# A change to a kernel

A Trainium2 kernel in raw Bass for eight cores. Each change is traced through the code before it is run; then its result is given, and at the end why.

## The inputs

The reference program's inputs, by name, type and shape, before any split over the cores:

~~~text
x: float32 [2, 512, 128]
cond_1024: float32 [2, 128]
L0_cond_w_q: float32 [128, 128]
L0_cond_b_q: float32 [128]
L0_cond_w_k: float32 [128, 128]
L0_cond_b_k: float32 [128]
L0_cond_w_v: float32 [128, 128]
L0_cond_b_v: float32 [128]
L0_cond_w_o: float32 [128, 128]
L0_cond_b_o: float32 [128]
L0_cond_w_f1: float32 [128, 512]
L0_cond_b_f1: float32 [512]
L0_cond_w_f2: float32 [512, 128]
L0_cond_b_f2: float32 [128]
L0_cond_w_ada: float32 [128, 768]
L0_cond_b_ada: float32 [768]
L0_ffn_wqkv: float32 [2, 128, 1536]
L0_ffn_q_scale: float32 [2, 64]
L0_ffn_k_scale: float32 [2, 64]
L0_ffn_wo: float32 [2, 512, 128]
L0_ffn_ln_g: float32 [2, 128]
L0_ffn_ln_b: float32 [2, 128]
L0_ffn_w1: float32 [2, 128, 682]
L0_ffn_b1: float32 [2, 682]
L0_ffn_w2: float32 [2, 341, 128]
L0_ffn_b2: float32 [2, 128]
~~~

## The kernel

This version passes the check below. Parts that the changes do not touch are left out, as marked.

~~~python
import math
from contextlib import ExitStack
import concourse.bass as bass
from concourse import mybir
F32 = mybir.dt.float32
F16 = mybir.dt.float16
BF16 = mybir.dt.bfloat16
I32 = mybir.dt.int32
ALU = mybir.AluOpType
ACT = mybir.ActivationFunctionType
AXX = mybir.AxisListType.X
P = 128
CORES_PER_BATCH = 4
WARM = 14
WIN = 64
QK_SCALE = 8.0
HALO = 2 * (WIN + 2)
EPS = 1e-7
MAX_TANH = 0.99998998641967773438
MAX_ARTANH = 0.5 * math.log((1 + MAX_TANH) / (1 - MAX_TANH))
EXP_SCALE_BITS = 12
RSQRT_MAGIC = 0x5F1A3FF9
RSQRT_A1, RSQRT_B1 = -3.1810379028320312, 2.9611756801605225
RSQRT_A2, RSQRT_B2 = -0.677375078201294, 0.9602981805801392
SMALL_NORM = 1 / 32
SMALL_RATIO = math.atanh(SMALL_NORM) / SMALL_NORM
HEADS, LOCAL_DIM, LOCAL_HEADS, DIM, FF, DEPTH = 16, 64, 8, 128, 512, 2
INNER = LOCAL_DIM * LOCAL_HEADS
HID = int(DIM * 4 * 2 / 3)
HID_CHUNKS = [(c, min(P, HID - c)) for c in range(0, HID, P)]
NH = len(HID_CHUNKS)
GROUPS = HEADS // 4
FF_CHUNKS = FF // P
LOCAL_TILES = 2
WINDOWS = LOCAL_TILES * 2 - 1
QUERIES = WINDOWS * WIN
PACKS = {
# ... lines 38 to 45 left out
def adaln_ffn_kernel(nc, x, ada_pack, eye_pack, pre_pack, post_pack, local_pack, layer_pack, out):
    S, D = x.shape
    T = S // P
    TQ = LOCAL_TILES
    SQ = TQ * P
    H, HD, G = HEADS, D // HEADS, GROUPS
    FC = FF_CHUNKS
    LD, LH = LOCAL_DIM, LOCAL_HEADS
    PAIRS = LH // 2
    HC = HID_CHUNKS
    NW = WINDOWS
    QN = QUERIES
    beta = lambda a, b: math.exp(math.lgamma(a) + math.lgamma(b) - math.lgamma(a + b))
    RATIO = beta(HD / 2, 0.5) / beta(D / 2, 0.5)
    UNITS = [(g, 0, SQ) for g in range(G - 1)] + [(G - 1, t * P, P) for t in range(TQ)]
    NU = len(UNITS)
    NS = NU * T
    with ExitStack() as ctx:
        def sb(name, shape, dt=F32):
            return ctx.enter_context(nc.sbuf_tensor(name, shape, dt))
        bank = ctx.enter_context(nc.psum_tensor("bank", [P, 8, 512], F32))
        def bk(i, n=512, at=0):
            return bank[:, i, at:at + n]
        parts = {}
        def pack(name, key=None):
            fields = PACKS[name]
            room = sb(f"pack_{key or name}", [P, sum(n for _, n in fields)])
            at = 0
            for field, n in fields:
                parts[field if key is None else (field, key)] = room[:, at:at + n]
                at += n
            return room
        ada_room, eye_room, pre_room, post_room, local_room = (pack(n) for n in ("ada", "eye", "pre", "post", "local"))
        layer_room = [pack("layer", l) for l in range(DEPTH)]
        eye_f = parts["eye"]
        w_kvq, b_kvq = parts["w_kvq"], parts["b_kvq"]
        w_ada = parts["w_ada"]
        w_o, b_o = parts["w_o"], parts["b_o"]
        w_f1, b_f1, b_f2 = parts["w_f1"], parts["b_f1"], parts["b_f2"]
        w_f2 = parts["w_f2"].rearrange("p (c n) -> p c n", c=FC)
        rope = [parts[n].rearrange("p (k t) -> p k t", k=2) for n in ("rope_q", "rope_k")]
        scales = parts["scales"].rearrange("p (l k) -> p l k", l=DEPTH)
        gather = parts["gather"].rearrange("p (r m) -> p r m", r=PAIRS)
        spread = parts["spread"].rearrange("p (r m) -> p r m", r=PAIRS)
        pick = parts["pick"].rearrange("p (a n) -> p a n", a=2)
        masks = parts["masks"]
        shift = parts["shift"].rearrange("p (k m) -> p k m", k=3)
        wqkv = [parts["wqkv", l] for l in range(DEPTH)]
        wqk_half = [parts["wqk_half", l] for l in range(DEPTH)]
        wo = [parts["wo", l].rearrange("p (c n) -> p c n", n=D) for l in range(DEPTH)]
        w1 = [parts["w1", l] for l in range(DEPTH)]
        w2 = [parts["w2", l].rearrange("p (c n) -> p c n", n=D) for l in range(DEPTH)]
        b1 = [parts["b1", l].rearrange("p (k c) -> p k c", k=2) for l in range(DEPTH)]
        ln = [parts["ln", l] for l in range(DEPTH)]
        b2 = [parts["b2", l] for l in range(DEPTH)]
        eye_h = sb("eye_h", [P, P], F16)
        eye_b = sb("eye_b", [P, P], BF16)
        mask_b = sb("mask_b", [P, NW, P], BF16)
        ones_col = sb("ones_col", [P, 1])
        warm = sb("warm", [P, P], F16)
        room = sb("room", [P, 9 * 1024])
        def carve(at, pattern, dt=F32, **sizes):
            n = math.prod(sizes.values()) // (4 // mybir.dt.size(dt))
            a = room[:, at[0]:at[0] + n]
            at[0] += n
            return (a if dt == F32 else a.bitcast(dt)).rearrange(f"p ({pattern}) -> p {pattern}", **sizes)
        in_attention, in_layers = [0], [0]
        x_in = sb("x_in", [P, T, D])
        cond_rep = sb("cond_rep", [P, P])
        ada_col = sb("ada_col", [P, 2])
        ada_row = sb("ada_row", [P, 4, D])
        bn6 = sb("bn6", [P, T, 12])
        mean_var = sb("mean_var", [P, T, 2])
        sml = sb("sml", [P, 32, T])
        n_heads = (2 * T + TQ) * H
        n_all = 2 * T + TQ
        root = sb("root", [P, 3, n_heads + n_all])
        xn = sb("xn", [P, T, D])
        hT = sb("hT", [P, S])
        hT_sq = sb("hT_sq", [P, S])
        u_kv = carve(in_attention, "t i h d", t=T, i=2, h=H, d=HD)
        u_q = carve(in_attention, "t h d", t=TQ, h=H, d=HD)
        u_sq = carve(in_attention, "t n", t=T, n=3 * D)
        norm2 = sb("norm2", [P, n_heads + n_all])
        factor = sb("factor", [P, n_heads + n_all])
        k_f = carve(in_attention, "t h d", t=T, h=H, d=HD)
        q_f = carve(in_attention, "t h d", t=TQ, h=H, d=HD)
        k_split = carve(in_attention, "t h i d", F16, t=T, h=H, i=4, d=HD)
        q_split = carve(in_attention, "t h i d", F16, t=TQ, h=H, i=4, d=HD)
        v_aug = sb("v_aug", [P, T, H, 32])
        k_T = sb("k_T", [P, G, S], F16)
        q_pad = sb("q_pad", [P, G, 4, SQ], F16)
        probs = carve(in_attention, "r i n", r=3, i=2, n=512)
        o_raw = sb("o_raw", [P, 2, SQ])
        den_r = sb("den_r", [P, TQ, 4])
        o_tok = sb("o_tok", [P, TQ, H, HD])
        o_T = sb("o_T", [P, SQ])
        a_sb = sb("a_sb", [P, TQ, D])
        w_sb = sb("w_sb", [P, TQ, D])
        junk = sb("junk", [P, 8, D], BF16)
        junk_act = sb("junk_act", [P, 4, D], BF16)
        x_mid = sb("x_mid", [P, TQ, D])
        z_T = sb("z_T", [P, FC, SQ])
        z_sq = sb("z_sq", [P, FC, SQ])
        x_layer = sb("x_layer", [P, DEPTH + 1, TQ, D])
        x_between = sb("x_between", [P, DEPTH, TQ, D])
        hs_T = sb("hs_T", [P, SQ])
        rope_l = [[sb(f"rope_{n}{l}", [P, 2, m]) for n, m in (("q", QN), ("k", SQ))] for l in range(DEPTH)]
        q_terms = carve(in_layers, "r i t", r=PAIRS, i=2, t=QN)
        k_terms = carve(in_layers, "r i t", r=PAIRS, i=2, t=SQ)
        q_sq = carve(in_layers, "r t", r=PAIRS, t=QN)
        k_sq = carve(in_layers, "r t", r=PAIRS, t=SQ)
        k_rot = carve(in_layers, "r t", r=PAIRS, t=SQ)
        qk_norm = sb("qk_norm", [P, 2 * WIN])
        qk_inv = sb("qk_inv", [P, 2 * WIN])
        q_inv = sb("q_inv", [P, NW * PAIRS])
        v_loc = sb("v_loc", [P, NW, LH, LD + 1])
        q_loc = sb("q_loc", [P, PAIRS, QN])
        k_loc = sb("k_loc", [P, PAIRS, SQ])
        less_max = sb("less_max", [P, NW, PAIRS])
        less_logit = sb("less_logit", [P, NW, PAIRS])
        p_loc = sb("p_loc", [P, NW, PAIRS, P])
        pT_loc = sb("pT_loc", [P, NW, PAIRS, P])
        o_den = sb("o_den", [P, NW, PAIRS])
        o_loc = sb("o_loc", [P, NW, PAIRS, LD])
        oT_loc = sb("oT_loc", [P, TQ, 2, 2, P])
        gate_T = sb("gate_T", [P, NH, SQ])
        names = """warm_s x_in_s ada_in eye_in pre_in post_in local_in layer_in_0 layer_in_1 out_s eyes zero_s
        cond_rep_s ada_mm ada_s dve_step ln_num ln_den xn_s xT_mm hT_s hsq_s hn_mm cut_s ucut_s u_pool qkv_mm u_s usq_s head_s v_s kq_f_s high_s split_s late_split_s
        qT_mm kT_mm qT_act qT_dve kT_act kT_dve scores_mm probs_s pv_mm oraw_s oturn_mm otok_s oT_mm oT_s wo_mm asq_s gated_s tanh_in tanh_s a_s
        h2_s h2T_mm h2T_s z_mm z_s zsq_s zn_mm z2_mm x_s rope_s
        lT_mm lT_act lT_dve lk_mm lq_mm lv_mm lksq_s lqsq_s lkterms_s lqterms_s lkrot_s lqrot_s lkn_mm lqn_mm lqkinv_s lkb_mm lkeys_s lpick_mm lqinv_s lv_s lvmid_s
        ls_mm lmax_s lp_s lpT_mm lpT_act lpT_dve lpv_mm lo_s loT_mm loT_s lwo_mm lx1_s lsh_mm lhn_s lhT_mm lhT_act lhT_dve lg_mm la_mm lgate_s lff_s lf2_mm""".split()
        q = {n: ctx.enter_context(nc.semaphore(n)) for n in names}
        ADA, ROW, XT, NORMS = 7, 0, (6, 1), 7
        QKV = (2, 3, 4, 5)
        IDLE = 5
        KT, QT = (0, 2, 4, 5), (6, 7)
        TURN, HEADS_T = 6, 5
        WO, H2T, Z, ZN, Z2 = 7, 4, (0, 1, 2, 3), (6, 7), (4, 5)
        of_tile = [range(4 * t, 4 * t + 4) for t in range(TQ)]
        each = lambda i: [of_tile[t][i] for t in range(TQ)]
        L_HS = (7, 5)
        L_K, L_Q = (0, 1, 2, 3), (4, 6, 5, 7)
        L_KN, L_V, L_KB, L_QI = 0, (1, 2), (4, 5, 6, 7), 3
        W_S, W_PT, W_PV, W_OT = (0, 1, 2), (4, 5, 6), (0, 1, 2), (4, 5, 6)
        W_WO = (W_OT[0], W_OT[2])
        F_GATE, F_HID, F_UP, F_OUT, F_HT = each(0), each(1), each(2), each(2), each(3)
        Q_ACT = ((0, 3), (1, 3), (0, 2))
        def turned_f16(b):
            return bk(b, G * P // 2).bitcast(F16).rearrange("p (g t) -> p g t", g=G)
        def twice(a):
            return a.rearrange("p t h d -> p (t h) d").unsqueeze(2).to_broadcast([P, a.shape[1] * H, 2, HD])
        def four(a):
            return a.rearrange("p t h i d -> p (t h) i d")
        block = ctx.enter_context(nc.Block())
        @block.sync
        def _(sp):
            sp.dma_start(x_in[:, :, :], x.rearrange("(t p) d -> p t d", p=P)).then_inc(q["x_in_s"], 16)
            sp.dma_start(ada_room[:, :], ada_pack).then_inc(q["ada_in"], 16)
            sp.dma_start(eye_room[:, :], eye_pack).then_inc(q["eye_in"], 16)
            sp.dma_start(pre_room[:, :], pre_pack).then_inc(q["pre_in"], 16)
            sp.dma_start(post_room[:, :], post_pack).then_inc(q["post_in"], 16)
            sp.dma_start(local_room[:, :], local_pack).then_inc(q["local_in"], 16)
            for l in range(DEPTH):
                sp.dma_start(layer_room[l][:, :], layer_pack[l]).then_inc(q[f"layer_in_{l}"], 16)
            for t in range(TQ):
                sp.wait_ge(q["x_s"], DEPTH * TQ + t + 1)
                sp.dma_start(out[t * P:(t + 1) * P, :], x_layer[:, DEPTH, t, :]).then_inc(q["out_s"], 16)
            sp.wait_ge(q["out_s"], 16 * TQ)
        @block.gpsimd
        def _(pool):
            pool_v = nc.gpsimd
            pool_v.memset(q_pad[:, :, :, :].rearrange("p g j t -> p (g j t)").bitcast(I32), 0).then_inc(q["zero_s"], 1)
            pool_v.memset(v_aug[:, :, :, :], 0.0).then_inc(q["zero_s"], 1)
            pool.wait_ge(q["zero_s"], 2)
            pool_v.memset(v_aug[:, :, :, HD:HD + 1], RATIO).then_inc(q["zero_s"], 1)
            pool_v.memset(oT_loc[:, 0, :, :, :], 0.0).then_inc(q["zero_s"], 1)
            pool_v.memset(v_loc[:, :, :, LD:LD + 1], 1.0).then_inc(q["zero_s"], 1)
            pool.wait_ge(q["ada_in"], 16)
            pool_v.tensor_copy(cond_rep[:, :], parts["cond"].to_broadcast([P, P])).then_inc(q["cond_rep_s"], 1)
            pool.wait_ge(q["eye_in"], 16)
            pool_v.tensor_copy(eye_h[:, :], eye_f).then_inc(q["eyes"], 1)
            pool_v.tensor_copy(eye_b[:, :], eye_f).then_inc(q["eyes"], 1)
            pool.wait_ge(q["pre_in"], 16)
            for t in range(TQ, T):
                pool.wait_ge(q["ucut_s"], t - TQ + 1)
                to = u_kv[:, t, :, :, :].rearrange("p i h d -> p (i h d)")
                pool_v.tensor_tensor(to, to, b_kvq[:, 0:2 * D], ALU.add).then_inc(q["u_pool"], 1)
            pool.wait_ge(q["zero_s"], 3)
            pool.wait_ge(q["head_s"], 1)
            kv_f = factor[:, 0:2 * T * H].rearrange("p (t i h) -> p t i h", t=T, i=2)
            for t in range(T):
                pool_v.tensor_tensor(v_aug[:, t, :, 0:HD], u_kv[:, t, 1, :, :],
                                     kv_f[:, t, 1, :].unsqueeze(2).to_broadcast([P, H, HD]), ALU.mult).then_inc(q["v_s"], 1)
            pool.wait_ge(q["high_s"], 3)
            ks = four(k_split[:, T // 2:])
            pool_v.tensor_tensor(ks[:, :, 1:4:2, :], twice(k_f[:, T // 2:]), ks[:, :, 0:3:2, :], ALU.subtract).then_inc(q["late_split_s"], 1)
            pool.wait_ge(q["local_in"], 16)
            for l in range(DEPTH):
                for x in range(2):
                    for k in range(2):
                        pool_v.tensor_scalar(rope_l[l][x][:, k, :], rope[x][:, k, :], scales[:, l, 2 * x + k:2 * x + k + 1], None,
                                             ALU.mult).then_inc(q["rope_s"], 1)
            for l in range(DEPTH):
                for r in range(PAIRS):
                    pool.wait_ge(q["lkterms_s"], l * PAIRS + r + 1)
                    pool_v.tensor_tensor(k_rot[:, r, :], k_terms[:, r, 0, :], k_terms[:, r, 1, :], ALU.add).then_inc(q["lkrot_s"], 1)
                for r in range(PAIRS):
                    pool.wait_ge(q["lqterms_s"], l * PAIRS + r + 1)
                    pool_v.tensor_tensor(q_loc[:, r, :], q_terms[:, r, 0, :], q_terms[:, r, 1, :], ALU.add).then_inc(q["lqrot_s"], 1)
                for t in range(TQ):
                    half = slice(WIN, P) if t == 0 else slice(0, WIN)
                    pool.wait_ge(q["lqrot_s"], (l + 1) * PAIRS)
                    pool.wait_ge(q["lv_s"], l * TQ + t + 1)
                    pool_v.tensor_copy(v_loc[half, 1, :, 0:LD], v_loc[half, 2 * t, :, 0:LD]).then_inc(q["lvmid_s"], 1)
        @block.tensor
        def _(pe):
            mm, tr = nc.tensor.matmul, nc.tensor.transpose
            def stay_awake(spare, n):
                for _ in range(n):
                    mm(bk(spare), warm[:, :], warm[:, :].unsqueeze(1).to_broadcast([P, 4, P]), start=True, stop=True)
            pe.wait_ge(q["warm_s"], 1)
            stay_awake(QKV[0], WARM)
            pe.wait_ge(q["ada_in"], 16)
            for k in range(2):
                last = mm(bank[:, ADA, k:k + 1], w_ada[:, k * D:(k + 1) * D], parts["cond"], start=True, stop=True)
            last.then_inc(q["ada_mm"], 1)
            pe.wait_ge(q["cond_rep_s"], 1)
            mm(bk(ROW), cond_rep[:, :], w_ada[:, 2 * D:6 * D], start=True, stop=True).then_inc(q["ada_mm"], 1)
            stay_awake(QKV[0], 6)
            pe.wait_ge(q["eye_in"], 16)
            for t in range(T):
                pe.wait_ge(q["xn_s"], t + 1)
                tr(bank[:, XT[t // 2], t % 2 * P:(t % 2 + 1) * P], xn[:, t, :], eye_f).then_inc(q["xT_mm"], 1)
            pe.wait_ge(q["pre_in"], 16)
            def project_in(t):
                pe.wait_ge(q["hT_s"], t // 2 + 1)
                n = 3 * D if t < TQ else 2 * D
                mm(bk(QKV[t], n), hT[:, t * P:(t + 1) * P], w_kvq[:, 0:n], start=True, stop=True).then_inc(q["qkv_mm"], 1)
            project_in(0)
            for i, half in enumerate((1, 0)):
                pe.wait_ge(q["hsq_s"], i + 1)
                for t in range(half * T // 2, (half + 1) * T // 2):
                    last = mm(bank[:, NORMS, 16 + t:17 + t], hT_sq[:, t * P:(t + 1) * P], ones_col[:, :], start=True, stop=True)
            last.then_inc(q["hn_mm"], 1)
            for t in range(1, T):
                project_in(t)
            for step, n in ((1, 6), (TQ, 21)):
                pe.wait_ge(q["u_s"], step)
                stay_awake(XT[0], n)
            pe.wait_ge(q["head_s"], 1)
            stay_awake(XT[0], 10)
            pe.wait_ge(q["eyes"], 1)
            for split, to, n, done in ((q_split, QT, TQ, "qT_mm"), (k_split, KT, T, "kT_mm")):
                for t in range(n):
                    if t < T // 2:
                        pe.wait_ge(q["split_s"], 1 if split is q_split else 2)
                    else:
                        pe.wait_ge(q["late_split_s"], 1)
                    for g in range(G):
                        last = tr(bank[:, to[t], :].bitcast(F16)[:, g * P:(g + 1) * P],
                                  split[:, t, 4 * g:4 * g + 4, :, :].rearrange("p a b c -> p (a b c)"), eye_h[:, :])
                    last.then_inc(q[done], 1)
                stay_awake(XT[1], 2 if split is q_split else 4)
            def scores(n):
                u, kt = divmod(n, T)
                g, first, width = UNITS[u]
                if n == 0:
# ... lines 315 to 339 left out
            def turn(u):
                pe.wait_ge(q["oraw_s"], u + 1)
                for at in range(0, UNITS[u][2], P):
                    last = tr(bk(TURN, P, at), o_raw[:, u % 2, at:at + P], eye_f)
                last.then_inc(q["oturn_mm"], 1)
            def heads_T(t):
                pe.wait_ge(q["otok_s"], NU - TQ + t + 1)
                tr(bk(HEADS_T, P, t * P), o_tok[:, t, :, :].rearrange("p h d -> p (h d)"), eye_f).then_inc(q["oT_mm"], 1)
            def project(t):
                pe.wait_ge(q["oT_s"], t + 1)
                mm(bk(WO, P, t * P), o_T[:, t * P:(t + 1) * P], w_o, start=False, stop=True, skip_group_check=True).then_inc(q["wo_mm"], 1)
            for n in range(NS + 4):
                if n < NS:
                    scores(n)
                if n == 1:
                    pe.wait_ge(q["post_in"], 16)
                    for t in range(TQ):
                        mm(bk(WO, P, t * P), eye_f, b_o, start=(t == 0), stop=False, skip_group_check=True)
# ... lines 358 to 379 left out
            def z_out(c):
                pe.wait_ge(q["z_s"], c + 1)
                for t in range(TQ):
                    last = mm(bk(Z2[t], D), z_T[:, c, t * P:(t + 1) * P], w_f2[:, c, :], start=(c == 0), stop=(c == FC - 1))
                return last
            def z_norm(c):
                pe.wait_ge(q["zsq_s"], c + 1)
                for t in range(TQ):
                    last = mm(bk(ZN[t], 1), z_sq[:, c, t * P:(t + 1) * P], ones_col[:, :], start=(c == 0), stop=(c == FC - 1))
                return last
# ... lines 390 to 400 left out
            def tokens_T(l, t):
                pe.wait_ge(q["x_s"], l * TQ + t + 1)
                x_l = x_layer[:, l]
                mm(bk(L_HS[t], P)[0:64], x_l[:, t, 0:64], eye_f, start=True, stop=True, skip_group_check=True)
                last = mm(bk(L_HS[t], P)[64:P], x_l[:, t, 64:D], shift[:, t, :], start=True, stop=(t == 0), skip_group_check=True)
                if t:
                    last = mm(bk(L_HS[t], P)[64:P], x_l[:, t - 1, 64:D], shift[:, 2, :], start=False, stop=True, skip_group_check=True)
                last.then_inc(q["lT_mm"], 1)
            def keys(l, r):
                if r == 0:
                    pe.wait_ge(q[f"layer_in_{l}"], 16)
                    pe.wait_ge(q["lT_act"], l + 1)
                    pe.wait_ge(q["lT_dve"], l + 1)
                for i, w in enumerate((wqkv, wqk_half)):
                    last = mm(bk(L_K[r], SQ, i * SQ), w[l][:, INNER + r * P:INNER + (r + 1) * P], hs_T[:, :], start=True, stop=True)
                last.then_inc(q["lk_mm"], 1)
            def queries(l, r):
                for i, w in enumerate((wqkv, wqk_half)):
                    last = mm(bk(L_Q[r], QN, i * QN), w[l][:, r * P:(r + 1) * P], hs_T[:, WIN:SQ], start=True, stop=True)
                last.then_inc(q["lq_mm"], 1)
            def values(l, t):
                pe.wait_ge(q["lkterms_s"], l * PAIRS + L_K.index(L_V[t]) + 1)
                mm(bk(L_V[t]), hs_T[:, t * P:(t + 1) * P], wqkv[l][:, 2 * INNER:], start=True, stop=True).then_inc(q["lv_mm"], 1)
# ... lines 424 to 447 left out
            def query_scales(l):
                pe.wait_ge(q["lkterms_s"], l * PAIRS + L_K.index(L_QI) + 1)
                for a in range(2):
                    last = mm(bank[WIN * a:WIN * a + WIN, L_QI, 0:NW * PAIRS], qk_inv[:, WIN:2 * WIN], pick[:, a, :],
                              start=True, stop=True, skip_group_check=True)
                last.then_inc(q["lpick_mm"], 1)
            def window_mask(l, j):
                if l == 0 and j == 0:
                    pe.wait_ge(q["eyes"], 3)
                if j:
                    pe.wait_ge(q["lv_s"], l * TQ + L_V.index(W_S[j]) + 1)
                mm(bk(W_S[j]), eye_b[:, :], mask_b[:, j, :].unsqueeze(1).to_broadcast([P, PAIRS, P]), start=True, stop=False)
# ... lines 460 to 468 left out
            def window_transpose(l, j):
                for r in range(PAIRS):
                    pe.wait_ge(q["lp_s"], (l * NW + j) * PAIRS + r + 1)
                    last = tr(bank[:, W_PT[j], r * P:(r + 1) * P], p_loc[:, j, r, :], eye_f)
                last.then_inc(q["lpT_mm"], 1)
# ... lines 474 to 488 left out
            def window_out(l, j):
                pe.wait_ge(q["lo_s"], l * NW + j + 1)
                for r in range(2):
                    last = tr(bank[:, W_OT[j], r * P:(r + 1) * P],
                              o_loc[:, j, 2 * r:2 * r + 2, :].rearrange("p r d -> p (r d)"), eye_f)
                last.then_inc(q["loT_mm"], 1)
            def tile_out(l, t):
                pe.wait_ge(q["loT_s"], l * NW + 2 * t + 1)
                for c in range(4):
                    last = mm(bk(W_WO[t], P, 3 * P), oT_loc[:, t, c // 2, c % 2, :], wo[l][:, c, :],
                              start=(c == 0), stop=(c == 3), skip_group_check=True)
                last.then_inc(q["lwo_mm"], 1)
            def shifted(l, t):
                pe.wait_ge(q["lx1_s"], l * TQ + t + 1)
                x_b = x_between[:, l]
                last = mm(bk(F_UP[t], 64), shift[:, t, :], x_b[:, t, 64:D], start=True, stop=(t == 0), skip_group_check=True)
                if t:
                    last = mm(bk(F_UP[t], 64), shift[:, 2, :], x_b[:, t - 1, 64:D], start=False, stop=True, skip_group_check=True)
                last.then_inc(q["lsh_mm"], 1)
            def norm_T(l, t):
                pe.wait_ge(q["lhn_s"], l * TQ + t + 1)
                tr(bk(F_HT[t], P), xn[:, t, :], eye_f).then_inc(q["lhT_mm"], 1)
            def up(l, t, to, at, done):
                pe.wait_ge(q[("lhT_act", "lhT_dve")[t]], l + 1)
                for c, (c0, cn) in enumerate(HC):
                    last = mm(bank[0:cn, to[t], c * P:(c + 1) * P], w1[l][:, at + c0:at + c0 + cn], hT[:, t * P:(t + 1) * P], start=True, stop=True)
                last.then_inc(q[done], 1)
            def down(l, t):
                for c, (c0, cn) in enumerate(HC):
                    pe.wait_ge(q["lff_s"], (l * TQ + t) * NH + c + 1)
                    last = mm(bk(F_OUT[t], D, SQ), gate_T[0:cn, c, t * P:(t + 1) * P], w2[l][0:cn, c, :], start=(c == 0), stop=(c == NH - 1))
                last.then_inc(q["lf2_mm"], 1)
            pe.wait_ge(q["local_in"], 16)
            for l in range(DEPTH):
                tokens_T(l, 0)
# ... lines 524 to 564 left out
        def _(act):
            ac = nc.scalar.activation
            def logs(step, n):
                act.wait_ge(q["ln_num"], step)
                ac(sml[:, 2, 0:n], sml[:, 0, 0:n], ACT.Ln, bias=ones_col[:, 0:1], scale=1.0)
                ac(sml[:, 3, 0:n], sml[:, 0, 0:n], ACT.Ln, bias=ones_col[:, 0:1], scale=-1.0).then_inc(q["ln_den"], 1)
            def tanh(step):
                act.wait_ge(q["tanh_in"], step)
                ac(sml[:, 9, 0:TQ], sml[:, 8, 0:TQ], ACT.Tanh).then_inc(q["tanh_s"], 1)
# ... lines 574 to 597 left out
            for half in range(T // 2):
                ts_ = slice(2 * half, 2 * half + 2)
                act.wait_ge(q["kq_f_s"], 2 + half)
                ac(four(k_split[:, ts_])[:, :, 0:3:2, :], twice(k_f[:, ts_]), ACT.Copy).then_inc(q["high_s"], 1)
            act.wait_ge(q["zero_s"], 1)
            for t, j in Q_ACT:
                act.wait_ge(q["qT_mm"], t + 1)
# ... lines 605 to 632 left out
            def key_squares(l, r):
                act.wait_ge(q["lk_mm"], l * PAIRS + r + 1)
                ac(k_sq[:, r, :], bk(L_K[r], SQ), ACT.Square).then_inc(q["lksq_s"], 1)
            def query_squares(l, r):
                act.wait_ge(q["lq_mm"], l * PAIRS + r + 1)
                ac(q_sq[:, r, :], bk(L_Q[r], QN), ACT.Square).then_inc(q["lqsq_s"], 1)
            def values(l, t):
                act.wait_ge(q["lv_mm"], l * TQ + t + 1)
                ac(v_loc[:, 2 * t, :, 0:LD], bk(L_V[t]).rearrange("p (h d) -> p h d", d=LD), ACT.Copy).then_inc(q["lv_s"], 1)
            def window_exp(l, j):
                act.wait_ge(q["lqinv_s"], l + 1)
                act.wait_ge(q["lmax_s"], l * NW + j + 1)
                to = p_loc[:, j, :, :].rearrange("p r (k c) -> p r k c", k=2)
                if j % 2 == 1:
                    to = to[:, :, ::-1, :]
                S4 = bk(W_S[j]).rearrange("p (r k c) -> p r k c", r=PAIRS, k=2)
                for r in range(PAIRS):
                    ac(to[:, r], S4[:, r], ACT.Exp, bias=less_logit[:, j, r:r + 1],
                       scale=q_inv[:, j * PAIRS + r:j * PAIRS + r + 1]).then_inc(q["lp_s"], 1)
            def window_probs_T(l, j):
                act.wait_ge(q["lpT_mm"], l * NW + j + 1)
                ac(pT_loc[:, j, :, :].rearrange("p r c -> p (r c)"), bk(W_PT[j]), ACT.Copy).then_inc(q["lpT_act"], 1)
            def window_out_T(l, j):
                act.wait_ge(q["loT_mm"], l * NW + j + 1)
                w = j + 1
                ac(oT_loc[:, w // 2, :, :, (w % 2) * WIN:(w % 2 + 1) * WIN],
                   bk(W_OT[j], 2 * P).rearrange("p (r a c) -> p r a c", r=2, a=2), ACT.Copy).then_inc(q["loT_s"], 1)
            def norm_T(l, t):
                act.wait_ge(q["lhT_mm"], l * TQ + t + 1)
                ac(hT[:, t * P:(t + 1) * P], bk(F_HT[t], P), ACT.Identity, scale=ln[l][:, 0:1], bias=ln[l][:, 1:2]).then_inc(q["lhT_act"], 1)
            def gate(l, t):
                act.wait_ge(q["lg_mm"], l * TQ + t + 1)
                for c, (c0, cn) in enumerate(HC):
                    ac(gate_T[0:cn, c, t * P:(t + 1) * P], bank[0:cn, F_GATE[t], c * P:(c + 1) * P], ACT.Gelu,
                       bias=b1[l][0:cn, 1, c:c + 1]).then_inc(q["lgate_s"], 1)
            act.wait_ge(q["zero_s"], 5)
            for l in range(DEPTH):
                act.wait_ge(q["lT_mm"], l * TQ + 1)
                ac(hs_T[:, 0:P], bk(L_HS[0], P), ACT.Copy).then_inc(q["lT_act"], 1)
                for r in range(PAIRS):
                    key_squares(l, r)
                for r in range(PAIRS):
                    query_squares(l, r)
                if l:
                    nc.scalar.preload_act_table(ACT.Exp)
                values(l, 0)
                values(l, 1)
                window_exp(l, 0)
                window_exp(l, 1)
                window_exp(l, 2)
                window_probs_T(l, 2)
                for j in range(NW):
                    window_out_T(l, j)
                nc.scalar.preload_act_table(ACT.Gelu)
                norm_T(l, 0)
                gate(l, 0)
                gate(l, 1)
        @block.vector
        def _(dve):
            v = nc.vector
            chain = [0]
            def mark(ins):
                chain[0] += 1
                ins.then_inc(q["dve_step"], 1)
                return chain[0]
            def after(step):
                dve.wait_ge(q["dve_step"], step)
            def link(ins):
                after(mark(ins))
            def tt(o, a, b, op):
                link(v.tensor_tensor(o, a, b, op))
            def ts(o, a, s1, op0, s2=None, op1=ALU.bypass):
                link(v.tensor_scalar(o, a, s1, s2, op0, op1))
            def stt(o, a, sc, b, op0, op1):
                link(v.scalar_tensor_tensor(o, a, sc, b, op0, op1))
            def rsqrt_parts(y, a, meanwhile=()):
                n = math.prod(a.shape[1:])
                like = a.shape[1:]
                f, u, w = (root[:, i, 0:n] if len(like) == 1 else root[:, i, 0:n].rearrange("p (k t) -> p k t", k=like[0]) for i in range(3))
                ts(y.bitcast(I32), a.bitcast(I32), -0.5, ALU.mult, float(RSQRT_MAGIC), ALU.add)
                if n == TQ:
                    for t in range(TQ):
                        last = v.scalar_tensor_tensor(f[:, t:t + 1], y[:, t:t + 1], y[:, t:t + 1], a[:, t:t + 1], ALU.mult, ALU.mult)
                    link(last)
                else:
                    tt(f, y, y, ALU.mult)
                    tt(f, f, a, ALU.mult)
                for step in meanwhile:
                    step()
                v.scalar_tensor_tensor(u, f, RSQRT_A1, f, ALU.add, ALU.mult)
                stt(w, f, RSQRT_A2, f, ALU.add, ALU.mult)
                return u, w
            def rsqrt(y, a, meanwhile=()):
                u, w = rsqrt_parts(y, a, meanwhile)
                stt(u, u, RSQRT_B1, y, ALU.add, ALU.mult)
                stt(y, w, RSQRT_B2, u, ALU.add, ALU.mult)
            def rsqrt_times(y, a, by, meanwhile=()):
                u, w = rsqrt_parts(y, a, meanwhile)
                v.scalar_tensor_tensor(u, u, RSQRT_B1, y, ALU.add, ALU.mult)
                stt(w, w, RSQRT_B2, by, ALU.add, ALU.mult)
                tt(y, u, w, ALU.mult)
            def cut(y, a, signal=None):
                u, w = rsqrt_parts(y, a)
                v.scalar_tensor_tensor(u, u, RSQRT_B1, y, ALU.add, ALU.mult)
                ts(w, w, RSQRT_B2, ALU.add, MAX_ARTANH, ALU.mult)
                if a.shape[1] == TQ:
                    for t in range(TQ):
                        last = v.scalar_tensor_tensor(y[:, t:t + 1], u[:, t:t + 1], w[:, t:t + 1], ones_col[:, :], ALU.mult, ALU.min)
                    link(last)
                else:
                    tt(y, u, w, ALU.mult)
                    v.tensor_scalar(y, y, 1.0, None, ALU.min).then_inc(q[signal], 1)
                    dve.wait_ge(q[signal], 1)
            def moments(src, n, written=None):
                steps = []
                for t in range(n):
                    if written:
                        after(written[t])
                    steps.append(mark(v.bn_stats(bn6[:, t, 0:6], src[:, t, :])))
                for t in range(n):
                    after(steps[t])
                    steps[t] = mark(v.bn_aggr(mean_var[:, t, :], bn6[:, t, 0:6]))
                return steps
            def inverse_std(n, step, moments_at, meanwhile=None):
                r = lambda k: sml[:, k, 0:n]
                K = 2 * SMALL_RATIO
                for t in range(n):
                    after(moments_at[t])
                    m = mean_var[:, t, 0:1]
                    last = v.scalar_tensor_tensor(sml[:, 0, t:t + 1], m, m, mean_var[:, t, 1:2], ALU.mult, ALU.add)
                link(last)
                v.tensor_scalar(r(13), r(0), float(D), None, ALU.mult)
                v.tensor_scalar(r(6), r(0), float(D), SMALL_NORM ** 2, ALU.mult, ALU.min)
                ts(r(1), r(0), float(D), ALU.mult, SMALL_NORM ** 2, ALU.max)
                series = (lambda: v.scalar_tensor_tensor(r(6), r(6), 3.75, r(6), ALU.add, ALU.mult),)
                rsqrt_times(r(4), r(1), r(1), series)
                v.tensor_scalar(r(6), r(6), -4 / 45 * K, K, ALU.mult, ALU.add)
                v.tensor_scalar(r(0), r(4), MAX_TANH, None, ALU.min).then_inc(q["ln_num"], 1)
                dve.wait_ge(q["ln_num"], step)
                tt(r(6), r(6), r(0), ALU.mult)
                stt(r(6), r(6), 1e-6, r(6), ALU.mult, ALU.mult)
                if meanwhile:
                    meanwhile()
                dve.wait_ge(q["ln_den"], step)
                tt(r(5), r(2), r(3), ALU.subtract)
                tt(r(4), r(5), r(5), ALU.mult)
                for t in range(n):
                    last = v.tensor_scalar(sml[:, 1, t:t + 1], sml[:, 4, t:t + 1], mean_var[:, t, 1:2], sml[:, 6, t:t + 1], ALU.mult, ALU.add)
                link(last)
                rsqrt_times(r(4), r(1), r(5))
            v.memset(warm[:, :], 1.0).then_inc(q["warm_s"], 1)
            v.memset(ones_col[:, :], 1.0)
            dve.wait_ge(q["x_in_s"], 16)
            moments_at = moments(x_in, T)
            def adaln_columns():
                dve.wait_ge(q["ada_mm"], 1)
                tt(ada_col[:, :], bk(ADA, 2), parts["b_ada"][:, 0:2], ALU.add)
                v.tensor_scalar(ada_col[:, 1:2], ada_col[:, 1:2], 1.0, None, ALU.add).then_inc(q["ada_s"], 1)
            inverse_std(T, 1, moments_at)
            for t in range(T):
                v.tensor_scalar(xn[:, t, :], x_in[:, t, :], mean_var[:, t, 0:1], sml[:, 4, t:t + 1], ALU.subtract, ALU.mult).then_inc(q["xn_s"], 1)
            adaln_columns()
            dve.wait_ge(q["ada_s"], 1)
            for half in range(2):
                dve.wait_ge(q["xT_mm"], (half + 1) * T // 2)
                if half:
                    dve.wait_ge(q["hsq_s"], 1)
                v.tensor_scalar(hT[:, half * S // 2:(half + 1) * S // 2], bk(XT[half], S // 2), ada_col[:, 1:2], ada_col[:, 0:1],
                                ALU.mult, ALU.add).then_inc(q["hT_s"], 1)
            dve.wait_ge(q["ada_mm"], 2)
            dve.wait_ge(q["pre_in"], 16)
            tt(ada_row[:, :, :].rearrange("p k d -> p (k d)"), bk(ROW), parts["b_row"], ALU.add)
            v.tensor_scalar(ada_row[:, 2, :], ada_row[:, 2, :], 1.0, None, ALU.add)
            dve.wait_ge(q["hn_mm"], 1)
            ts(sml[:, 6, :], bk(NORMS, T, 16), EPS * EPS, ALU.max)
            cut(sml[:, 7, :], sml[:, 6, :], "cut_s")
            norms = lambda a: a[:, 0:n_heads]
            kv2 = norm2[:, 0:2 * T * H].rearrange("p (t i h) -> p t i h", t=T, i=2)
            q2 = norm2[:, 2 * T * H:n_heads].rearrange("p (t h) -> p t h", t=TQ)
            def head_squares(t):
                dve.wait_ge(q["usq_s"], t + 1)
                last = v.tensor_reduce(kv2[:, t, :, :].rearrange("p i h -> p (i h)"), u_sq[:, t, 0:2 * D].rearrange("p (h d) -> p h d", d=HD), AXX, ALU.add)
                if t < TQ:
                    last = v.tensor_reduce(q2[:, t, :], u_sq[:, t, 2 * D:].rearrange("p (h d) -> p h d", d=HD), AXX, ALU.add)
                return last
            for t in range(TQ):
                dve.wait_ge(q["qkv_mm"], t + 1)
                f = sml[:, 7, t:t + 1]
                if t < TQ:
                    v.scalar_tensor_tensor(u_q[:, t, :, :].rearrange("p h d -> p (h d)"), bk(QKV[t], D, 2 * D), f, b_kvq[:, 2 * D:], ALU.mult, ALU.add)
                v.scalar_tensor_tensor(u_kv[:, t, :, :, :].rearrange("p i h d -> p (i h d)"), bk(QKV[t], 2 * D), f, b_kvq[:, 0:2 * D],
                                       ALU.mult, ALU.add).then_inc(q["u_s"], 1)
            for t in range(T):
                last = head_squares(t)
            link(last)
            link(v.tensor_reduce(norm2[:, n_heads:], norm2[:, 0:n_heads].rearrange("p (i h) -> p i h", h=H), AXX, ALU.add))
            ts(norm2[:, :], norm2[:, :], EPS * EPS, ALU.max)
            rsqrt(factor[:, :], norm2[:, :])
            ts(factor[:, n_heads:], factor[:, n_heads:], RATIO * MAX_ARTANH, ALU.mult, RATIO, ALU.min)
            hf = factor[:, 0:n_heads].rearrange("p (i h) -> p i h", h=H)
            v.scalar_tensor_tensor(hf, hf, MAX_ARTANH, factor[:, n_heads:].unsqueeze(2).to_broadcast([P, n_all, H]),
                                   ALU.mult, ALU.min).then_inc(q["head_s"], 1)
            dve.wait_ge(q["head_s"], 1)
            kv_f = factor[:, 0:2 * T * H].rearrange("p (t i h) -> p t i h", t=T, i=2)
            q_ff = factor[:, 2 * T * H:n_heads].rearrange("p (t h) -> p t h", t=TQ)
            v.scalar_tensor_tensor(q_f[:, :, :, :].rearrange("p t h d -> p (t h) d"), u_q[:, :, :, :].rearrange("p t h d -> p (t h) d"),
                                   2.0 ** EXP_SCALE_BITS, q_ff.rearrange("p t h -> p (t h)").unsqueeze(2).to_broadcast([P, TQ * H, HD]),
                                   ALU.mult, ALU.mult).then_inc(q["kq_f_s"], 1)
            for half in range(T // 2):
                for t in (2 * half, 2 * half + 1):
                    last = v.scalar_tensor_tensor(k_f[:, t, :, :], u_kv[:, t, 0, :, :], 2.0 ** EXP_SCALE_BITS,
                                                  kv_f[:, t, 0, :].unsqueeze(2).to_broadcast([P, H, HD]), ALU.mult, ALU.mult)
                last.then_inc(q["kq_f_s"], 1)
            dve.wait_ge(q["high_s"], 1)
            qs = four(q_split)
            v.tensor_tensor(qs[:, :, 2:4, :], twice(q_f), qs[:, :, 0:2, :], ALU.subtract).then_inc(q["split_s"], 1)
            dve.wait_ge(q["high_s"], 2)
            ks = four(k_split[:, 0:2])
            v.tensor_tensor(ks[:, :, 1:4:2, :], twice(k_f[:, 0:2]), ks[:, :, 0:3:2, :], ALU.subtract).then_inc(q["split_s"], 1)
            dve.wait_ge(q["zero_s"], 1)
            def turned_queries(t):
                dve.wait_ge(q["qT_mm"], t + 1)
                for j in range(4):
                    if (t, j) not in Q_ACT:
                        rows = slice(32 * j, 32 * j + 32)
                        last = v.tensor_copy(q_pad[rows, :, j, t * P:(t + 1) * P], turned_f16(QT[t])[rows])
                last.then_inc(q["qT_dve"], 1)
            for t in range(TQ):
                turned_queries(t)
            for t in range(1, T):
                dve.wait_ge(q["kT_mm"], t + 1)
                v.tensor_copy(k_T[:, :, t * P:(t + 1) * P], turned_f16(KT[t])).then_inc(q["kT_dve"], 1)
            dve.wait_ge(q["local_in"], 16)
            v.tensor_copy(mask_b[:, :, :].rearrange("p w c -> p (w c)"), masks).then_inc(q["eyes"], 1)
            def heads_T(t):
                dve.wait_ge(q["oT_mm"], t + 1)
                v.tensor_copy(o_T[:, t * P:(t + 1) * P], bk(HEADS_T, P, t * P)).then_inc(q["oT_s"], 1)
            for u, (g, first, width) in enumerate(UNITS):
                if u == NU - 1:
                    heads_T(0)
                dve.wait_ge(q["pv_mm"], (u + 1) * T)
                if u >= 2:
                    dve.wait_ge(q["oturn_mm"], u - 1)
                v.tensor_copy(o_raw[:, u % 2, 0:width], bk(4 + u % 2, width)).then_inc(q["oraw_s"], 1)
                dve.wait_ge(q["oturn_mm"], u + 1)
                tiles = slice(first // P, (first + width) // P)
                results = bk(TURN, width).rearrange("p (t j e) -> p t j e", j=4, e=32)
                over = den_r[:, tiles, :]
                link(v.reciprocal(over, results[:, :, :, HD]))
                v.tensor_tensor(o_tok[:, tiles, 4 * g:4 * g + 4, :], results[:, :, :, 0:HD],
                                over.unsqueeze(3).to_broadcast([P, width // P, 4, HD]), ALU.mult).then_inc(q["otok_s"], 1)
            heads_T(1)
            def mobius_step(a, i_gate, x_old, x_new, step, signal=None):
                r = lambda k: sml[:, k, 0:TQ]
                for t in range(TQ):
                    if step == 2:
                        dve.wait_ge(q["a_s"], t + 1)
                    v.tensor_tensor(w_sb[:, t, :], a[:, t, :], ada_row[:, i_gate, :], ALU.mult).then_inc(q["gated_s"], 1)
                for t in range(TQ):
                    dve.wait_ge(q["gated_s"], (step - 1) * TQ + t + 1)
                    for i, (k, b) in enumerate(((11, w_sb[:, t, :]), (12, x_old[:, t, :]))):
                        last = v.tensor_tensor_reduce(out=junk[:, 2 * t + i, :], in0=w_sb[:, t, :], in1=b, scale=1.0, scalar=0.0,
                                                      op0=ALU.mult, op1=ALU.add, accum_out=sml[:, k, t:t + 1])
                link(last)
# ... lines 897 to 919 left out
                after(of_w)
                terms = [mark(v.tensor_scalar(w_sb[:, t, :], w_sb[:, t, :], col(15, t), None, ALU.mult)) for t in range(TQ)]
                after(under)
                ts(r(18), r(18), EPS, ALU.max)
# ... lines 924 to 929 left out
                for t in range(TQ):
                    after(sums[t])
                    last = v.tensor_scalar(x_new[:, t, :], w_sb[:, t, :], col(20, t), None, ALU.mult)
                    if signal:
                        last.then_inc(q[signal], 1)
# ... lines 935 to 937 left out
            dve.wait_ge(q["wo_mm"], TQ)
            x_mid_at = mobius_step(bk(WO, SQ).rearrange("p (t d) -> p t d", d=D), 0, x_in, x_mid, 1)
            moments_at = moments(x_mid, TQ, x_mid_at)
            def centre():
                for t in range(TQ):
                    v.scalar_tensor_tensor(xn[:, t, :], x_mid[:, t, :], mean_var[:, t, 0:1], ada_row[:, 2, :], ALU.subtract, ALU.mult)
            inverse_std(TQ, 2, moments_at, centre)
            shifted = [mark(v.scalar_tensor_tensor(xn[:, t, :], xn[:, t, :], sml[:, 4, t:t + 1], ada_row[:, 1, :], ALU.mult, ALU.add))
                       for t in range(TQ)]
# ... lines 947 to 953 left out
            for t in range(TQ):
                v.tensor_scalar(xn[:, t, :], xn[:, t, :], sml[:, 7, t:t + 1], None, ALU.mult).then_inc(q["h2_s"], 1)
            for c in range(FC):
                dve.wait_ge(q["z_mm"], c + 1)
                v.tensor_scalar(z_T[:, c, :], bk(Z[c], SQ), b_f1[:, c:c + 1], None, ALU.add).then_inc(q["z_s"], 1)
            dve.wait_ge(q["zn_mm"], 1)
            ts(sml[:, 6, 0:TQ], bank[:, ZN[0]:ZN[-1] + 1, 0], EPS * EPS, ALU.max)
# ... lines 961 to 966 left out
            def done(t, ins):
                step_of[t] = mark(ins)
            def ready(t):
                after(step_of[t])
            scratch = lambda t, i, n: root[:, i, WIN * t:WIN * t + n]
            def guess(t, y, a):
                ready(t)
                done(t, v.tensor_scalar(y.bitcast(I32), a.bitcast(I32), -0.5, float(RSQRT_MAGIC), ALU.mult, ALU.add))
            def quadratics(t, n):
                ready(t)
                f, u, w = (scratch(t, i, n) for i in range(3))
                v.scalar_tensor_tensor(u, f, RSQRT_A1, f, ALU.add, ALU.mult)
                done(t, v.scalar_tensor_tensor(w, f, RSQRT_A2, f, ALU.add, ALU.mult))
            def first_quadratic(t, y, n):
                ready(t)
                u = scratch(t, 1, n)
                done(t, v.scalar_tensor_tensor(u, u, RSQRT_B1, y, ALU.add, ALU.mult))
            def second_quadratic(t, y, n):
                ready(t)
                done(t, v.scalar_tensor_tensor(y, scratch(t, 2, n), RSQRT_B2, scratch(t, 1, n), ALU.add, ALU.mult))
            def second_tokens(l):
                dve.wait_ge(q["lT_mm"], (l + 1) * TQ)
                v.tensor_copy(hs_T[:, P:SQ], bk(L_HS[1], P)).then_inc(q["lT_dve"], 1)
            def key_terms(l, r):
                dve.wait_ge(q["lksq_s"], l * PAIRS + r + 1)
                v.tensor_tensor(k_terms[:, r, :, :], bk(L_K[r]).rearrange("p (i t) -> p i t", i=2), rope_l[l][1][:, :, :],
                                ALU.mult).then_inc(q["lkterms_s"], 1)
            def query_terms(l, r):
                dve.wait_ge(q["lqsq_s"], l * PAIRS + r + 1)
                v.tensor_tensor(q_terms[:, r, :, :], bk(L_Q[r], 2 * QN).rearrange("p (i t) -> p i t", i=2), rope_l[l][0][:, :, :],
                                ALU.mult).then_inc(q["lqterms_s"], 1)
            def square_of_guess(t, y, n):
                ready(t)
                done(t, v.tensor_tensor(scratch(t, 0, n), y, y, ALU.mult))
            def miss_of_guess(t, a, n):
                ready(t)
                done(t, v.tensor_tensor(scratch(t, 0, n), scratch(t, 0, n), a, ALU.mult))
            def lengths(l):
                n = 2 * WIN
                dve.wait_ge(q["lkn_mm"], l + 1)
                dve.wait_ge(q["lqn_mm"], l + 1)
                done(0, v.tensor_scalar(qk_norm[:, :], bk(L_KN, n), 1e-24, None, ALU.max))
                guess(0, qk_inv[:, :], qk_norm[:, :])
                square_of_guess(0, qk_inv[:, :], n)
# ... lines 1011 to 1015 left out
            def query_scales(l):
                dve.wait_ge(q["lpick_mm"], l + 1)
                v.tensor_copy(q_inv[:, :], bk(L_QI, NW * PAIRS)).then_inc(q["lqinv_s"], 1)
            def unit_keys(l, c):
                dve.wait_ge(q["lkb_mm"], l + 1)
                dve.wait_ge(q["lkrot_s"], (l + 1) * PAIRS)
                at = slice(c * WIN, (c + 1) * WIN)
                v.tensor_tensor(k_loc[:, :, at], k_rot[:, :, at], bk(L_KB[c], PAIRS * WIN).rearrange("p (r t) -> p r t", r=PAIRS),
                                ALU.mult).then_inc(q["lkeys_s"], 1)
            def window_max(l, j):
                dve.wait_ge(q["ls_mm"], l * NW + j + 1)
                S4 = bk(W_S[j]).rearrange("p (r c) -> p r c", r=PAIRS)
                link(v.tensor_reduce(less_max[:, j, :], S4, AXX, ALU.max, negate=True))
                dve.wait_ge(q["lqinv_s"], l + 1)
                v.tensor_tensor(less_logit[:, j, :], less_max[:, j, :], q_inv[:, j * PAIRS:(j + 1) * PAIRS], ALU.mult).then_inc(q["lmax_s"], 1)
            def window_probs_T(l, j):
                dve.wait_ge(q["lpT_mm"], l * NW + j + 1)
                v.tensor_copy(pT_loc[:, j, :, :].rearrange("p r c -> p (r c)"), bk(W_PT[j])).then_inc(q["lpT_dve"], 1)
            def window_normalise(l, j):
                dve.wait_ge(q["lpv_mm"], l * NW + j + 1)
                O4 = bk(W_PV[j], PAIRS * (LD + 1)).rearrange("p (r d) -> p r d", r=PAIRS)
                link(v.reciprocal(o_den[:, j, :], O4[:, :, LD]))
                v.tensor_tensor(o_loc[:, j, :, :], O4[:, :, 0:LD], o_den[:, j, :].unsqueeze(2).to_broadcast([P, PAIRS, LD]),
                                ALU.mult).then_inc(q["lo_s"], 1)
            col = lambda k, t: sml[:, k, t:t + 1]
            def add_attention(l, t):
                dve.wait_ge(q["lwo_mm"], l * TQ + t + 1)
                v.tensor_tensor(x_between[:, l, t, :], x_layer[:, l, t, :], bk(W_WO[t], P, 3 * P), ALU.add).then_inc(q["lx1_s"], 1)
            def early_features(l, t):
                dve.wait_ge(q["lx1_s"], l * TQ + t + 1)
                v.bn_stats(bn6[:, t, 0:6], x_between[:, l, t, 0:64])
                v.tensor_copy(xn[:, t, 0:64], x_between[:, l, t, 0:64])
            def late_features(l, t):
                dve.wait_ge(q["lsh_mm"], l * TQ + t + 1)
                done(t, v.bn_stats(bn6[:, t, 6:12], bk(F_UP[t], 64)))
            def moments_of(t):
                ready(t)
                done(t, v.bn_aggr(mean_var[:, t, :], bn6[:, t, :]))
                v.tensor_copy(xn[:, t, 64:D], bk(F_UP[t], 64))
            def variance(t):
                ready(t)
                done(t, v.tensor_scalar(col(1, t), mean_var[:, t, 1:2], 1e-5, None, ALU.add))
            def miss(t):
                ready(t)
                done(t, v.scalar_tensor_tensor(scratch(t, 0, 1), col(5, t), col(5, t), col(1, t), ALU.mult, ALU.mult))
            def centre_and_scale(l, t):
                ready(t)
                v.tensor_scalar(xn[:, t, :], xn[:, t, :], mean_var[:, t, 0:1], col(5, t), ALU.subtract, ALU.mult).then_inc(q["lhn_s"], 1)
            def residual(l, t):
                to = x_layer[:, l + 1, t, :]
                done(t, v.tensor_tensor(to, x_between[:, l, t, :], b2[l], ALU.add))
                if l == DEPTH - 1:
                    ready(t)
                    done(t, v.tensor_tensor(to, to, x_in[:, t, :], ALU.add))
            def gated(l, t):
                dve.wait_ge(q["la_mm"], l * TQ + t + 1)
                for c, (c0, cn) in enumerate(HC):
                    dve.wait_ge(q["lgate_s"], (l * TQ + t) * NH + c + 1)
                    to = gate_T[0:cn, c, t * P:(t + 1) * P]
                    v.scalar_tensor_tensor(to, bank[0:cn, F_HID[t], c * P:(c + 1) * P], b1[l][0:cn, 0, c:c + 1], to,
                                           ALU.add, ALU.mult).then_inc(q["lff_s"], 1)
            def add_feed_forward(l, t):
                ready(t)
                to = x_layer[:, l + 1, t, :]
                dve.wait_ge(q["lf2_mm"], l * TQ + t + 1)
                v.tensor_tensor(to, to, bk(F_OUT[t], D, SQ), ALU.add).then_inc(q["x_s"], 1)
# ... lines 1082 to 1130 left out
def _constants(first, S):
# ... lines 1132 to 1136 left out
    t = np.arange(first, first + n).astype(f)
    fr = (t[:, None] * inv[None, :]).astype(f)
    fr = np.concatenate([fr, fr], -1)
    base = (half + f(0.4 * LOCAL_DIM)) / f(1.4 * LOCAL_DIM)
    power = (t - S // 2) / f(WIN // 2)
    sc = (base[None, :] ** power[:, None]).astype(f)
    sc = np.concatenate([sc, sc], -1)
    cos, sin = np.cos(fr).astype(f), np.sin(fr).astype(f)
    sign = np.concatenate([-np.ones(LOCAL_DIM // 2, f), np.ones(LOCAL_DIM // 2, f)])
    by_dim = lambda a: np.tile(a.astype(f).T, (2, 1))
    rope_k = np.concatenate([by_dim(cos / sc), by_dim(sign * sin / sc)], 1)
    rope_q = np.concatenate([by_dim((cos * sc)[WIN:]), by_dim((sign * sin * sc)[WIN:])], 1)
    i = np.arange(P)[:, None] % WIN
    c = np.arange(P)[None, :]
    start = [first + j * WIN for j in range(WINDOWS)]
    masks = [np.where((c >= i) & (c <= i + WIN) & ((s + c >= 0) | (s + WIN + i < 0)), f(0), f(-1e30)) for s in start]
# ... lines 1153 to 1165 left out
        for to in range(1, P):
# ... lines 1167 to 1169 left out
def _pack(name, fields):
    import numpy as np
    return np.ascontiguousarray(np.concatenate([np.asarray(fields[field]).reshape(P, n) for field, n in PACKS[name]], 1))
def kernel(**inputs):
# ... lines 1174 to 1179 left out
    B, S, D = x.shape
# ... lines 1181 to 1198 left out
    for l in range(DEPTH):
# ... lines 1200 to 1206 left out
        scales += [np.tile(s, 2) for s in (qs, swap(qs), ks, swap(ks))]
# ... lines 1208 to 1224 left out
    args = [nc.dram_tensor(f"in_{n}", maps[0][n].shape, _mybir.dt.from_np(maps[0][n].dtype), kind="ExternalInput").ap()
            for n in ("x", "ada", "eye", "pre", "post", "local", "layer")]
    args.append(nc.dram_tensor("out_0", (n_local, D), _mybir.dt.float32, kind="ExternalOutput").ap())
# ... lines 1228 to 1232 left out
~~~

## The check

Each version is built for the chip and then run in the instruction-level simulator with its race detector on. The run must end, and the outputs must be finite and agree with the reference within bounds. A version can fail by a data race, a semaphore race, a deadlock, NaN or inf, wrong values, a read of memory that it has not written, or a refusal by the build. The simulator fills memory that was never written with NaN and refuses most reads of bytes that still belong to an earlier tile.

## Change 1, to the kernel above

~~~diff
--- before.py
+++ after.py
@@ -201,7 +201,8 @@
         block = ctx.enter_context(nc.Block())
         @block.sync
         def _(sp):
-            sp.dma_start(x_in[:, :, :], x.rearrange("(t p) d -> p t d", p=P)).then_inc(q["x_in_s"], 16)
+            for t in range(T):
+                sp.dma_start(x_in[:, t, :], x[t * P:(t + 1) * P, :]).then_inc(q["x_in_s"], 16)
             sp.dma_start(ada_room[:, :], ada_pack).then_inc(q["ada_in"], 16)
             sp.dma_start(eye_room[:, :], eye_pack).then_inc(q["eye_in"], 16)
             sp.dma_start(pre_room[:, :], pre_pack).then_inc(q["pre_in"], 16)
@@ -743,11 +744,13 @@
                     tt(y, u, w, ALU.mult)
                     v.tensor_scalar(y, y, 1.0, None, ALU.min).then_inc(q[signal], 1)
                     dve.wait_ge(q[signal], 1)
-            def moments(src, n, written=None):
+            def moments(src, n, written=None, arrived=None):
                 steps = []
                 for t in range(n):
                     if written:
                         after(written[t])
+                    if arrived:
+                        dve.wait_ge(arrived, 16 * (t + 1))
                     steps.append(mark(v.bn_stats(bn6[:, t, 0:6], src[:, t, :])))
                 for t in range(n):
                     after(steps[t])
@@ -782,8 +785,7 @@
                 rsqrt_times(r(4), r(1), r(5))
             v.memset(warm[:, :], 1.0).then_inc(q["warm_s"], 1)
             v.memset(ones_col[:, :], 1.0)
-            dve.wait_ge(q["x_in_s"], 16)
-            moments_at = moments(x_in, T)
+            moments_at = moments(x_in, T, arrived=q["x_in_s"])
             def adaln_columns():
                 dve.wait_ge(q["ada_mm"], 1)
                 tt(ada_col[:, :], bk(ADA, 2), parts["b_ada"][:, 0:2], ALU.add)
~~~

### Trace

1. The diff, hunk by hunk.
 - Sync block: the one load of `x_in[:, :, :]` becomes T loads of `x_in[:, t, :]` from `x[t * P:(t + 1) * P, :]`, each adding 16 to `x_in_s`.
 - `moments`: a new parameter `arrived`; in the first loop the vector engine waits `arrived >= 16 * (t + 1)` before `bn_stats` of tile t.
 - Call site: `dve.wait_ge(q["x_in_s"], 16)` goes, and `moments(x_in, T, arrived=q["x_in_s"])` replaces the plain call.

2. Value of T. `S, D = x.shape`, `T = S // P`. The code uses `QKV = (2, 3, 4, 5)` indexed by t, `KT` of four banks, and `XT[t // 2]` with two entries, so T = 4. D = DIM = 128. The loads run for t = 0, 1, 2, 3, and the full count is 64.

3. Bytes and shapes. The old pattern `(t p) d -> p t d` puts row t*128+p at `x_in[p, t, :]`. The new load t puts rows t*128 to t*128+127 on partitions 0 to 127 of slot t: the same mapping. Both sides are [128, 128] fp32 with 512-byte contiguous runs, well inside the sync queue's descriptor limit. The destinations are disjoint, with t = 0 filling columns 0 to 127 and t = 3 filling 384 to 511. Shapes are legal.

4. Does `x_in_s >= 16` mean tile 0 has landed? The sync block issues the four loads with no wait between them, so all four may be in flight on one semaphore. The Trainium skill's page on DMA says that a transfer's 16 comes from up to 16 SDMA engines that finish independently, each adding 1 as its own share lands. It warns that when two transfers in flight share a semaphore, the later one's early completions can fill the earlier one's count.

5. First trip by hand. With 128 partitions on both sides, k = 16, so each load's semaphore contribution is sixteen separate +1s. Suppose engines 0 to 14 have finished load 0 and engine 15 has not. That gives 15. Engine 0 goes on to load 1 and finishes its share: the count is 16. The wait for t = 0 passes, and `v.bn_stats(bn6[:, 0, 0:6], x_in[:, 0, :])` reads partitions that engine 15 has yet to write. Nothing else orders that read: the instructions before it are `memset`s of `warm` and `ones_col`.

6. Middle trip and last. For t = 1 the threshold is 32, which loads 2 and 3 can help to fill; for t = 2 it is 48, which load 3 can help to fill. For t = 3 it is 64 = 4 * 16, the total of all increments, so only that wait proves that everything landed. The three intermediate waits can be met by different sets of increments.

7. Could queue order restore the meaning? All four loads sit on the sync engine's row. The same page states that completion is not FIFO per issuing engine, so issue order does not make load 0's sixteen increments arrive before load 1's first. Per engine the increments are ordered, but the count across sixteen engines is not. The ambiguity stands.

8. Other readers of `x_in`. The `xn` loop `v.tensor_scalar(xn[:, t, :], x_in[:, t, :], ...)` follows `moments` in the vector stream, behind the wait for 64. `mobius_step(..., x_in, x_mid, 1)` and `residual` also come later on that stream. These are covered by the total.

9. Other callers of `moments`. `moments(x_mid, TQ, x_mid_at)` passes `written` positionally; `arrived` stays None and the branch is skipped. The new argument is a semaphore used by truth value in `if arrived:`. The `q` entries are objects handed to `wait_ge`, and nothing printed gives them a false truth value. If the branch were somehow skipped, `bn_stats` would read unordered bytes, which would not be a pass either.

10. Hang and build. Increments total 64 and the largest wait is 64, so every wait is reachable. No semaphore is cleared, and no other printed line waits on `x_in_s`. The later sync loads wait on nothing new. The vector chain counter `dve_step` gets the same number of marks. No memory is added.

11. Weighing. The hang, shape and build questions close. What remains is one semaphore shared by four concurrent transfers with waits at 16, 32 and 48. The read of tile data before landing is a consequence of that, possible on some schedules, whereas the ambiguous wait is in the structure on every schedule: increments from different transfers can meet it, and the first is the wait at 16. A race detector that follows semaphore increments should name the wait itself, ahead of a data race on `x_in`. The forecast is a semaphore race on `x_in_s`.

Verdict before the run: it fails with a semaphore race (chance of passing: 8 in 100).

### Result

The version failed with a semaphore race.

~~~text
SemaphoreRace: DVE (I-1334) waits for semaphore $101 x_in_s >= 16, which can be met by SP (I-52) (incremented it to 16) and also by SP (I-55) (incremented it to 64): on hardware the wait may pass after either.
~~~

## Trying a fix

Steps 4 to 6 found it: DVE's wait `x_in_s >= 16` is the t = 0 wait in `moments`. SP's I-52, reaching 16, and I-55, reaching 64, are the first and last tile loads. Each load needs its own semaphore, which keeps the per-tile waits.

~~~diff
--- before.py
+++ after.py
@@ -171,5 +171,5 @@
         oT_loc = sb("oT_loc", [P, TQ, 2, 2, P])
         gate_T = sb("gate_T", [P, NH, SQ])
-        names = """warm_s x_in_s ada_in eye_in pre_in post_in local_in layer_in_0 layer_in_1 out_s eyes zero_s
+        names = """warm_s x_in_0 x_in_1 x_in_2 x_in_3 ada_in eye_in pre_in post_in local_in layer_in_0 layer_in_1 out_s eyes zero_s
         cond_rep_s ada_mm ada_s dve_step ln_num ln_den xn_s xT_mm hT_s hsq_s hn_mm cut_s ucut_s u_pool qkv_mm u_s usq_s head_s v_s kq_f_s high_s split_s late_split_s
         qT_mm kT_mm qT_act qT_dve kT_act kT_dve scores_mm probs_s pv_mm oraw_s oturn_mm otok_s oT_mm oT_s wo_mm asq_s gated_s tanh_in tanh_s a_s
@@ -203,5 +203,5 @@
         def _(sp):
             for t in range(T):
-                sp.dma_start(x_in[:, t, :], x[t * P:(t + 1) * P, :]).then_inc(q["x_in_s"], 16)
+                sp.dma_start(x_in[:, t, :], x[t * P:(t + 1) * P, :]).then_inc(q[f"x_in_{t}"], 16)
             sp.dma_start(ada_room[:, :], ada_pack).then_inc(q["ada_in"], 16)
             sp.dma_start(eye_room[:, :], eye_pack).then_inc(q["eye_in"], 16)
@@ -751,5 +751,5 @@
                         after(written[t])
                     if arrived:
-                        dve.wait_ge(arrived, 16 * (t + 1))
+                        dve.wait_ge(arrived[t], 16)
                     steps.append(mark(v.bn_stats(bn6[:, t, 0:6], src[:, t, :])))
                 for t in range(n):
@@ -786,5 +786,5 @@
             v.memset(warm[:, :], 1.0).then_inc(q["warm_s"], 1)
             v.memset(ones_col[:, :], 1.0)
-            moments_at = moments(x_in, T, arrived=q["x_in_s"])
+            moments_at = moments(x_in, T, arrived=[q[f"x_in_{t}"] for t in range(T)])
             def adaln_columns():
                 dve.wait_ge(q["ada_mm"], 1)
~~~

Each new semaphore gets 16 from one load only, so each wait for 16 proves its tile landed, and the vector stream has passed all four before the `xn` loop. The printed names grow from 108 to 111, below the 256 on the core, of which some are reserved. T = 4 matches the four names. The remaining risk is a left-out line that still names `x_in_s` or reads `x_in` on another engine, which seems unlikely. Chance of passing: 93 in 100.

The patched version passed the check.

The run confirms the patch, though not on a chip. It cures the fault and gives up neither the four loads nor a per-tile wait, and it adds no order beyond them. The forecast's risk that a left-out line still names `x_in_s` did not come true. No other place needs mending: the two stores on `out_s` share one semaphore, but the only printed wait on it asks for their full total, `16 * TQ`.

## Why change 1 failed

The rule is on the Trainium skill's DMA page: a transfer's 16 is up to sixteen separate increments from engines that finish independently, so on a semaphore shared by transfers in flight together only their full total proves a landing. Before the change `x_in_s` had one load and one wait for its 16, and that protected `bn_stats`. On a chip an early read could give wrong values; the page records such stale reads on trn2, but this kernel was not run there.

The trace in hindsight. The forecast before the first run was right. Steps 4 to 7 decided it, and their arithmetic holds: 4 × 16 = 64, k = 16 for 128 partitions, and 15 + 1 = 16. Step 2 inferred T = 4 from bank lists, and the count of 64 in the message agrees. Step 9 left the truth value of `arrived` to an assumption; the failing wait shows that the branch ran. The early read in step 11 follows from the same fault, and the patched version orders it.

To carry over. When one load is split into several that are in flight together, check that no increment from a transfer that a partial wait does not mean can help to meet it. Such an increment is safe when it is ordered after the wait, or after the increments that the wait counts. Where nothing orders the transfers that share a semaphore, only their full total shows that the data has landed, and one semaphore per transfer keeps the partial waits.
